# A change to a kernel

A Trainium2 kernel in Tile. Each change is traced through the code before it is run; then its result is given, and at the end why.

## The inputs

From the reference program:

~~~python
kernel_name = 'mk_conv_seq_d2_conv_nchw512_64207e'
def setup_inputs(seed: int = 0):
    np.random.seed(seed)
    _w = jnp.asarray
    def _rec_inputs():
        import jax
        import jax.numpy as jnp
        _gk = jax.random.key(seed)
        x = -0.0002928 + 1 * jax.random.normal(jax.random.fold_in(_gk, 1), (8, 512, 32, 32), jnp.float32)
        return x
    x = _rec_inputs()
    def _L0_conv_setup():
        import jax, jax.numpy as jnp
        import numpy as np
        GROUPS = 8
        N_HEADS = 8
        EPS = 1e-05
        key = jax.random.key(seed)
        ks = jax.random.split(key, 3)
        B, C, H, W = (8, 512, 32, 32)
        x = jax.random.normal(ks[0], (B, C, H, W), dtype=jnp.float32)
        qkv_w = jax.random.normal(ks[1], (3 * C, C), dtype=jnp.float32) * (1.0 / np.sqrt(C))
        proj_w = jax.random.normal(ks[2], (C, C), dtype=jnp.float32) * (1.0 / np.sqrt(C))
        return {'x': x, 'norm_gamma': jnp.ones((C,), jnp.float32), 'norm_beta': jnp.zeros((C,), jnp.float32), 'qkv_w': qkv_w, 'qkv_b': jnp.zeros((3 * C,), jnp.float32), 'proj_w': proj_w, 'proj_b': jnp.zeros((C,), jnp.float32)}
    _L0_conv_all = _L0_conv_setup()
    _L0_conv_in = {k: v for k, v in _L0_conv_all.items() if k in ('norm_gamma', 'norm_beta', 'qkv_w', 'qkv_b', 'proj_w', 'proj_b', )}
    del _L0_conv_all
    def _L1_conv_setup():
        import jax, jax.numpy as jnp
        import numpy as np
        EPS = 1e-05
        GROUPS = 8
        NUM_HEADS = 8
        def _group_norm(x, w, b):
            B, C, H, W = x.shape
            xg = x.reshape(B, GROUPS, -1)
            mean = xg.mean(axis=-1, keepdims=True)
            var = xg.var(axis=-1, keepdims=True)
            xn = ((xg - mean) * jax.lax.rsqrt(var + EPS)).reshape(B, C, H, W)
            return xn * w[None, :, None, None] + b[None, :, None, None]
        key = jax.random.key(seed)
        ks = jax.random.split(key, 6)
        C = 512
        s = 1.0 / np.sqrt(C)
        return {'x': jax.random.normal(ks[0], (8, C, 32, 32), dtype=jnp.float32), 'gn_w': jnp.ones((C,), jnp.float32), 'gn_b': jnp.zeros((C,), jnp.float32), 'wq': jax.random.normal(ks[1], (C, C), jnp.float32) * s, 'bq': jnp.zeros((C,), jnp.float32), 'wk': jax.random.normal(ks[2], (C, C), jnp.float32) * s, 'bk': jnp.zeros((C,), jnp.float32), 'wv': jax.random.normal(ks[3], (C, C), jnp.float32) * s, 'bv': jnp.zeros((C,), jnp.float32), 'wp': jax.random.normal(ks[4], (C, C), jnp.float32) * s, 'bp': jnp.zeros((C,), jnp.float32)}
    _L1_conv_all = _L1_conv_setup()
    _L1_conv_in = {k: v for k, v in _L1_conv_all.items() if k in ('gn_w', 'gn_b', 'wq', 'bq', 'wk', 'bk', 'wv', 'bv', 'wp', 'bp', )}
    del _L1_conv_all
    return {
        "x": x,
        "L0_conv_norm_gamma": _L0_conv_in["norm_gamma"],
        "L0_conv_norm_beta": _L0_conv_in["norm_beta"],
        "L0_conv_qkv_w": _L0_conv_in["qkv_w"],
        "L0_conv_qkv_b": _L0_conv_in["qkv_b"],
        "L0_conv_proj_w": _L0_conv_in["proj_w"],
        "L0_conv_proj_b": _L0_conv_in["proj_b"],
        "L1_conv_gn_w": _L1_conv_in["gn_w"],
        "L1_conv_gn_b": _L1_conv_in["gn_b"],
        "L1_conv_wq": _L1_conv_in["wq"],
        "L1_conv_bq": _L1_conv_in["bq"],
        "L1_conv_wk": _L1_conv_in["wk"],
        "L1_conv_bk": _L1_conv_in["bk"],
        "L1_conv_wv": _L1_conv_in["wv"],
        "L1_conv_bv": _L1_conv_in["bv"],
        "L1_conv_wp": _L1_conv_in["wp"],
        "L1_conv_bp": _L1_conv_in["bp"],
    }
~~~

## The kernel

This version passes the check below. Parts that the changes do not touch are left out, as marked.

~~~python
from collections import deque
from contextlib import ExitStack
import concourse.bass as bass
import concourse.tile as tile
from concourse import mybir
from concourse._compat import with_exitstack
from concourse.masks import make_identity
F32 = mybir.dt.float32
BF16 = mybir.dt.bfloat16
I32 = mybir.dt.int32
AF = mybir.ActivationFunctionType
ALU = mybir.AluOpType
# ... lines 13 to 15 left out
DRAM = bass.MemoryType.DRAM
P = 128
B, C, H, W = 8, 512, 32, 32
# ... lines 19 to 24 left out
NC = C // P
NT = S // P
HALF = S // 2
# ... lines 28 to 31 left out
LEAD = 2
RP = 32
NQ = P // RP
CH = C // 2
A11, S3, A12, A22, S1, S2, S4 = range(7)
NW = 7
K, V, Q, O = range(4)
FACTOR = {1: A11, 2: A12, 3: S4, 4: A22, 5: S1, 6: S2, 7: S3}
ORDER = (1, 5, 6, 2, 7, 3, 4)
OUTER = (1, 2, 6, 5, 7, 3, 4)
LAST_ORDER = (1, 5, 6, 7, 2, 3, 4)
QT = HALF // 2
RING = 6
# ... lines 45 to 53 stand in the diff
        at = layer * NVEC + which + cc
        return self.vec_sb[:, at : at + 1]
def make_constants(nc, const, env, vecs):
    env.vec_sb = const.tile([P, 2 * NVEC], F32, name="vec_sb")
# ... lines 58 to 61 left out
    for g in range(P // gsize):
        sl = slice(g * gsize, (g + 1) * gsize)
# ... lines 64 to 70 left out
):
    nc = tc.nc
    xpool = ctx.enter_context(tc.tile_pool(name="xpool", bufs=2))
    acts = ctx.enter_context(tc.tile_pool(name="acts", bufs=1))
    epool = ctx.enter_context(tc.tile_pool(name="epool", bufs=PARTS + RING))
    apool = ctx.enter_context(tc.tile_pool(name="apool", bufs=2))
    small = ctx.enter_context(tc.tile_pool(name="small", bufs=2))
    dram = ctx.enter_context(tc.tile_pool(name="dram", bufs=2, space=DRAM))
    wdram = ctx.enter_context(tc.tile_pool(name="wdram", bufs=1, space=DRAM))
    ps, turns = {}, [0]
    out_bias = acts.tile([P, 2, NC], F32, name="out_bias")
    out_step = acts.tile([P, 2, 2], F32, name="out_step")
    bias_step = acts.tile([P, 2, 2, 2], F32, name="bias_step")
    lmax = acts.tile([RP, 2, RP], F32, name="lmax")
    nc.gpsimd.memset(lmax, 1.0)
    rmax = acts.tile([RP, 2, RP], F32, name="rmax")
    nc.gpsimd.memset(rmax, 1.0)
    jobs = [(b0 + i, layer) for b0 in range(0, B, 2) for layer in range(2) for i in range(2)]
    xs = {}
    todo = []
    clock = [0.0]
    def later(delay, fn):
        todo.append((clock[0] + delay, fn))
    def advance(us):
        clock[0] += us
        due = sorted((t for t in todo if t[0] <= clock[0]), key=lambda t: t[0])
        for t in due:
            todo.remove(t)
            t[1]()
    def banks(half, use):
        if half in ps:
            ps.pop(half)[0].__exit__(None, None, None)
        turns[0] += 1
        guard = tc.tile_pool(
            name=f"ps{half}_{turns[0]}", bufs=2 if use == "two" else 1, space=PSUM,
            side=("left", "right")[half], reuse_waits="tile",
        )
        ps[half] = (guard, guard.__enter__())
# ... lines 109 to 112 left out
    def raw_block(layer, which, i, j):
        if which == O:
            w, at = wp[layer], 0
        else:
            w, at = wqkv[layer], {Q: 0, K: C, V: 2 * C}[which]
        cols = slice(at + i * CH, at + (i + 1) * CH)
        return w[j * CH : (j + 1) * CH, cols].rearrange("(cc p) o -> p cc o", p=P)
    factors, deep, begins = {}, {}, []
    def load_blocks(w, layer, which):
        for i in range(2):
            for j in range(2):
                nc.sync.dma_start(w[:, 2 * j + i], raw_block(layer, which, i, j))
    def factor(w, part):
        if part == 0:
            nc.vector.tensor_add(w[:, S1], w[:, S3], w[:, A22])
        elif part == 1:
            nc.vector.tensor_sub(w[:, S2], w[:, S1], w[:, A11])
        elif part == 2:
            nc.vector.tensor_sub(w[:, S3], w[:, A11], w[:, S3])
        else:
# ... lines 133 to 143 stand in the diff
        if not plan or len(held) == RING:
            return
        key = plan.popleft()
        n, which, o = key
        layer = jobs[n][1]
        w = epool.tile([P, NW, P], F32, tag="e", name=f"w_{which}_{n}_{o}")
        held[key] = w
        if (which, layer, o) in deep:
            nc.sync.dma_start(w, deep[which, layer, o])
        else:
            if o in BLOCK:
                src = raw_block(layer, which, *BLOCK[o])
            else:
                src = factors[which, layer][:, FACTOR[o]]
            nc.sync.dma_start(wide(w), src)
            if which != V:
                raw.add(key)
    def prepare(key):
# ... lines 162 to 164 left out
        n, which, o = key
        w = held[key]
        for part in range(4):
            factor(w, part)
# ... lines 169 to 191 stand in the diff
    def wide(w):
        return w.rearrange("p a b -> p (a b)")[:, : 2 * CH].rearrange("p (cc o) -> p cc o", cc=2)
    def x_tile(b):
        xs[b] = xpool.tile([P, NC, S], F32, tag="x", name=f"x_{b}")
        return xs[b]
    def load_x(b):
        for cc in range(NC):
            nc.sync.dma_start(xs[b][:, cc, :], x[b, cc * P : (cc + 1) * P, :])
    class Norm:
        def __init__(self, n):
            b, layer = jobs[n]
# ... lines 203 to 229 left out
        def sums_alone(self, cc):
            off, mv = self.off[:, cc : cc + 1], self.mv[:, cc, :]
            def first():
# ... lines 233 to 235 left out
            return first, lambda: nc.vector.tensor_scalar(mv, mv, 1.0 / S, None, ALU.mult)
# ... lines 237 to 244 left out
        def groups(self):
# ... lines 246 to 257 left out
            for h in range(2):
                src = dg[h * NC : (h + 1) * NC].rearrange("c k -> (c k)").unsqueeze(0)
# ... lines 260 to 263 left out
        def factors(self, chunks):
# ... lines 265 to 269 left out
        def apply(self, cc, cols=slice(0, S), scalar=True):
            to_, x, one = xn[0][:, cc, cols], xs[self.b][:, cc, cols], slice(cc, cc + 1)
# ... lines 272 to 279 left out
        def by_products(self, c, half, tag):
            dev = small.tile([P, 1], F32, tag="dev", name=f"dev_{c}", bufs=2)
            one = slice(c, c + 1)
            mean, mul, off = self.mr[:, one, 0], self.mul[:, one], self.off[:, one]
            box = []
# ... lines 285 to 306 left out
    def norm_steps(n):
# ... lines 308 to 310 left out
        def factors():
# ... lines 312 to 322 left out
        steps = [norm.groups, factors] + [lambda cc=cc: norm.apply(cc) for cc in range(NC)]
# ... lines 324 to 384 left out
    def half_phase(n, which, group, order):
        steps = []
        begins.clear()
        for i in range(2):
            by = {b: bank(i, b, f"{b}_{which}_{n}_{i}") for b in ("zyuv", "uvzy")[i]}
            product, put5, put, begin = group(i)
# ... lines 391 to 394 left out
        for o in order:
            key = (n, which, o)
            turns = (1, 0) if o == order[-1] and n > 0 else (0, 1)
            def first(o=o, i=turns[0]):
# ... lines 399 to 407 left out
    def v_phase(n, order, first=None):
        vt[0] = acts.tile([P, NT, C], F32, tag="v", name=f"v_{n}")
        dst, src = vt[0], xn[0]
        def group(i):
            s5 = epool.tile([P, 2, HALF], F32, tag="e", name=f"s5_{n}_{i}")[:, 0, :]
            begun = []
            def one(o, ps, ti, cc, start):
# ... lines 415 to 432 left out
            def put(oh, sh, ps):
                t0 = sh * NT // 2 + 2 * i
                to_ = dst[:, t0 : t0 + 2, oh * CH : (oh + 1) * CH]
                if sh == 0:
                    nc.scalar.copy(to_, tokens(ps))
                else:
                    nc.vector.tensor_add(to_, tokens(ps), tokens(s5))
            return product, lambda ps: nc.scalar.copy(s5, ps), put, begin
        return half_phase(n, V, group, order)
    def sums_of_four(r, slots):
        def blk(a, b):
            return r[:, a, b * QT : (b + 1) * QT]
        def first():
# ... lines 446 to 450 left out
        return first, second
    class OutputSums:
        def __init__(self, n):
            self.n, self.src, self.at = n, qt[0], {}
        def steps(self, c):
            def first():
# ... lines 457 to 460 left out
                elif c == 3:
                    slots = []
                    for i in range(2):
                        t = apool.tile([P, HALF], F32, tag="px", name=f"os_{n}_{c}_{i}")
# ... lines 465 to 473 left out
                self.pair = sums_of_four(right(self.src, to[0], OUTER[c]), slots)
                self.pair[0]()
            return [first, lambda: self.pair[1]()]
    def deep_phases(n, extra, outs=None, early=()):
        dst = {}
        with_v = n >= DEEP_V
        kinds = ((V,) if with_v else ()) + ((O,) if outs else ()) + (K, Q)
        chains = [(which, o) for which in kinds for o in (OUTER_V if which == V else OUTER)]
# ... lines 482 to 488 stand in the diff
                if key in holds:
                    holds[key] -= 1
                    if holds[key] == 0:
                        del holds[key]
        def p_tile(key, name, uses):
            while len(holds) >= PARTS:
                assert values or outer
                next_work(len(chains), True)
            holds[key] = uses
            return epool.tile([P, 2, HALF], F32, tag="e", name=name)
        def spend(us):
# ... lines 500 to 516 stand in the diff
            elif extra and extra[0][0] <= c - base and room > 0.65:
                us, fn = 0.65, extra.popleft()[1]
            else:
                return False
            fn()
            spend(us)
            return True
        def pump(c, limit):
            while free_at[0] < clock[0] + AHEAD and next_work(c, limit=limit):
                pass
# ... lines 527 to 534 stand in the diff
                (0.0, 20.0, 2, 0.7, c2[1]), (0.0, 21.5, 3, 0.75, c3[0]), (0.0, 22.5, 3, 0.7, c3[1]),
                (0.0, 25.5, 4, 1.14, combined[1]), (0.0, 27.5, 4, 0.75, c4[0]),
                (0.0, 28.5, 4, 0.7, c4[1]), (27.0, 30.5, 5, 0.75, c5[0]), (27.0, 31.5, 5, 0.7, c5[1]),
                (0.0, 33.0, 6, 1.14, combined[2]), (31.0, 34.5, 6, 0.75, c6[0]),
                (31.0, 35.5, 6, 0.7, c6[1]),
            ):
# ... lines 541 to 547 stand in the diff
            return dst[which][:, 2 * oh : 2 * oh + 2, sh * HALF : (sh + 1) * HALF]
        def begin(c):
            which, o = chains[c]
            m = job(which)
            b, layer = jobs[m]
            if o == OUTER[0] and which in (K, Q):
                name = "k" if which == K else "q"
                dst[which] = acts.tile([P, NC, S], F32, tag=name, name=f"{name}_{n}")
                (kt if which == K else qt)[0] = dst[which]
            if c + 2 < len(chains):
                ahead, oo = chains[c + 2]
                prepare((job(ahead), ahead, oo))
            if which == O and not with_v and c in (3, 4):
                soon.extend(outs.steps(c + 2))
            if which == O:
                while any(for_ <= c - base for _, _, for_, _, _ in planned):
                    planned.popleft()[-1]()
            if which == V and c == 1:
                vt[0] = acts.tile([P, NT, C], F32, tag="v", name=f"v_{n}")
            if which == O or o not in PLACE:
                uses = {1: 2, 6: 2, 5: 2, 7: 2}.get(o, 1) if which == O else 2 if o == 1 else 1
                e = p_tile((which, o), f"p_{n}_{c}", uses)
                if which == V:
                    e = e.rearrange("p a (b c) -> p (a b) c", b=2)
# ... lines 572 to 577 stand in the diff
            ends = c + 1 == len(chains)
            names = "yvzu" if ends else ("vyuz", "zyuv")[(c // 2) % 2]
            z, y, u, w = (bank(half, b, f"{b}d_{n}_{c}")[:, :QT] for b in names)
            if which == O:
                r = right(outs.src, to[0], o)
# ... lines 583 to 595 left out
            def bias(oo):
# ... lines 597 to 599 left out
                if which == O:
# ... lines 601 to 604 left out
                if o == 3:
                    return bias_step[:, layer, int(which == Q), oo : oo + 1]
                return env.vec(layer, BK if which == K else BQ, oc)
            def product(i, ps, start):
                if which == V:
                    for ti in range(2):
                        tokens = slice(ti * P, (ti + 1) * P)
                        nc.tensor.matmul(
                            ps[:, tokens], moving[i][:, tokens], lhs[:, FACTOR[i], :],
# ... lines 614 to 616 left out
                nc.tensor.matmul(
                    ps, lhs[:, FACTOR[i], :], moving[i], start=start, stop=True,
                    skip_group_check=True,
                )
            def put(oo, ph, ps):
                if which == V:
                    nc.scalar.copy(
                        e[:, 2 * ph : 2 * ph + 2, oo * P : (oo + 1) * P],
                        ps.rearrange("p (t c) -> p t c", t=2),
                    )
                    return
                to_ = e[:, oo, ph * QT : (ph + 1) * QT]
                b = bias(oo)
                if ph == 0:
                    if b is None:
                        nc.scalar.copy(to_, ps)
                    else:
                        nc.scalar.activation(to_, ps, AF.Identity, bias=b)
                elif ends and oo == 1:
                    nc.scalar.activation(to_, ps, AF.Identity, bias=b)
                    nc.vector.tensor_add(to_, to_, s5)
                elif b is None:
                    nc.vector.tensor_add(to_, ps, s5)
                else:
                    nc.vector.scalar_tensor_tensor(to_, ps, b, s5, ALU.add, ALU.add)
            return chain(product, lambda ps: nc.scalar.copy(s5, ps), put, z, y, u, w)
        def end(c):
            which, o = chains[c]
            m = job(which)
            used((m, which, o))
            def p(k):
                return tiles[which, k]
            def add(to_, a, b, frees):
# ... lines 650 to 658 stand in the diff
                def plus(to_, a):
# ... lines 660 to 670 stand in the diff
                    4: ((7, 4),),
                }.get(o, ()):
                    plus(*step)
                return
            if which == O:
                b, layer = jobs[m]
                xt = xs[b]
                def more(oh, sh, part, moved=False):
                    cols = slice(sh * HALF, (sh + 1) * HALF)
                    to_ = xt[:, 2 * oh : 2 * oh + 2, cols]
                    def go():
                        if moved:
                            nc.gpsimd.dma_start(to_, p(part), accum_op=ALU.add)
                        else:
                            nc.vector.tensor_add(to_, to_, p(part))
                        let_go((which, part))
                        parts[oh, sh] -= 1
                        waiting[oh, sh] -= 1
                        if layer == 1 and parts[oh, sh] == 0:
                            rows = slice(oh * CH, (oh + 1) * CH)
                            later(8.0 if moved else 2.0, lambda: nc.sync.dma_start(
# ... lines 692 to 697 stand in the diff
                        go()
                    else:
                        outer.append(go)
                        free.append(go)
                if o == 1:
                    more(0, 0, 1, m > 0)
                elif o == 2:
                    more(0, 0, 2, True)
                elif o == 6:
                    add(p(6), p(6), p(1), 1)
                    more(0, 1, 6)
                elif o == 5:
                    more(0, 1, 5)
                    more(1, 1, 5, m in (0, 2))
                elif o == 7:
# ... lines 713 to 715 left out
                elif o == 3:
                    more(0, 1, 3, True)
                elif o == 4:
# ... lines 719 to 722 left out
            }.get(o, ()):
                add(p(to_), p(to_), p(a), a)
        live, parts = {}, {(0, 0): 2, (0, 1): 3, (1, 1): 2, (1, 0): 2}
        waiting, free = dict.fromkeys(parts, 0), []
        soon, outer = deque(early), deque()
        def thunk(i, c, j):
            def go():
                if with_v and not began:
                    began.append(clock[0])
                    free_at[0] = clock[0] + TAIL
# ... lines 733 to 736 left out
                if with_v:
                    if chains[c][0] != V and order[j] in (7, 3):
                        spend(0.38)
                    pump(c, limits[i] and clock[0] + limits[i])
                elif order[j] in (7, 3):
                    if soon:
                        soon.popleft()()
                    elif outer:
                        outer.popleft()()
                        while outer and outer[0] in free:
                            outer.popleft()()
                    elif extra and extra[0][0] <= c:
                        extra.popleft()[1]()
                if j == 6:
                    end(c)
                    if c + 1 == len(chains):
                        while outer:
                            outer.popleft()()
                        assert not values and not planned
                advance(takes(c))
            return go
        def takes(c):
            return 0.446 if chains[c][0] == V else 0.432
        for which, o in chains[:2]:
            prepare((job(which), which, o))
        at = sorted((7 * c + 2 * j, c, j) for c in range(len(chains)) for j in range(7))
        at = [(c, j) for _, c, j in at]
        c = len(chains) - 1
        at[-10:] = [
            (c, 0), (c - 1, 4), (c, 1), (c, 2), (c - 1, 5), (c - 1, 6), (c, 3), (c, 4), (c, 5), (c, 6)
# ... lines 767 to 773 stand in the diff
            limits.append(limit)
            if chains[c][0] != V and (LAST_ORDER if c + 1 == len(chains) else ORDER)[j] == 7:
                limit = takes(c) + SLACK
            if limit is not None:
                limit += takes(c)
        limits.reverse()
        return [thunk(i, c, j) for i, (c, j) in enumerate(at)], plan_sums
    def last_weights(n):
        w = acts.tile([P, NW, 2, CH], F32, tag="deep", name="w_last")
        nc.sync.dma_start(w, factors[O, jobs[n][1]])
        return w
    def last_right(sh, o):
        at = slice(sh * QT, (sh + 1) * QT)
# ... lines 787 to 791 left out
    def last_sums(sh):
        def start():
            if sh == 0:
                tx[0] = acts.tile([P, 3, 2, HALF], F32, tag="t", name="t_last")
            nc.vector.tensor_sub(last_right(sh, 5), last_right(sh, 7), last_right(sh, 1))
# ... lines 797 to 803 left out
    def last_proj(n, w, sh):
        b, layer = jobs[n]
        xt = xs[b]
        by = {t: bank(sh, t, f"{t}_last_{sh}") for t in ("zyuv", "uvzy")[sh]}
        z, y, u, w5 = (by[t] for t in "zyuv")
        def product(o, ps, start):
            r = last_right(sh, o)
            for oc in range(2):
                for cc in range(2):
                    nc.tensor.matmul(
                        ps[:, oc * QT : (oc + 1) * QT],
                        w[:, FACTOR[o], cc, oc * P : (oc + 1) * P], r[:, cc, :],
# ... lines 816 to 826 left out
        def put(oh, ph, ps):
            to_ = quarter(oh, ph)
            for a in range(2):
                oc = 2 * oh + a
                nc.vector.scalar_tensor_tensor(
                    to_[:, a], chunks(ps)[:, a], out_bias[:, layer, oc : oc + 1], to_[:, a],
                    ALU.add, ALU.add,
                )
                nc.sync.dma_start(
                    out[b, oc * P : (oc + 1) * P, sh * HALF + ph * QT : sh * HALF + (ph + 1) * QT],
                    to_[:, a],
                )
# ... lines 839 to 842 left out
    class Attention:
# ... lines 844 to 852 left out
        def scores(self, i, tag="sc"):
            n, q, k = self.n, self.q, self.k
            groups, steps, es = self.groups, self.steps, self.es
# ... lines 856 to 871 left out
        def add(self, i):
            g, kc = self.steps[i]
            first = 2 * self.pairs(g)
# ... lines 875 to 893 left out
        def values(self, i):
            n, v = self.n, self.v
            groups, steps, es, po = self.groups, self.steps, self.es, self.po
# ... lines 897 to 915 left out
        def take(self, g, middle=None):
            n, q = self.n, self.q
            hp, sh = self.groups[g]
            to_ = q[:, hp, sh * HALF : (sh + 1) * HALF]
            p = self.po.pop(g)
            px = apool.tile([P, HALF], F32, tag="px", name=f"px_{n}_{g}")
            nc.scalar.copy(px, p[:, 0, :])
            if middle is None:
                nc.vector.tensor_add(to_, p[:, 1, :], px)
                return
            middle()
            py = apool.tile([P, HALF], F32, tag="px", name=f"py_{n}_{g}")
            nc.scalar.copy(py, p[:, 1, :])
            nc.vector.tensor_add(to_, py, px)
        def reduce(self, g):
# ... lines 931 to 934 left out
            nc.vector.tensor_reduce(
                self.r[:, 0, m, :], self.acc.pop(g).rearrange("p j (b e) -> p (j b) e", e=RP), AX.X,
# ... lines 937 to 940 left out
            before = self.groups[g - 1]
# ... lines 942 to 945 left out
            r, first = self.r, slice(0, RP)
            ends = g + 1 == len(self.groups)
            lt = small.tile([RP, 2, RP], F32, tag="lt", name=f"lt_{n}_{g}", bufs=1)
            ri = small.tile([P, 2, 2, RP // 2], F32, tag="ri", name=f"ri_{n}_{g}", bufs=1)
            box = []
            def gather():
                for i in range(1, NQ):
                    src, to_ = r[i * RP : (i + 1) * RP, 0], r[first, i]
                    if ends:
                        nc.vector.tensor_copy(to_, src)
                    else:
                        nc.sync.dma_start(to_, src)
            def invert():
                inv = ri[first].rearrange("p m j b -> p m (j b)")
                nc.vector.tensor_reduce(lt, r[first].rearrange("p a m b -> p m b a"), AX.X, ALU.add)
                nc.vector.reciprocal(inv, lt)
                box.append(apool.tile([P, 2, HALF], F32, tag="rb", name=f"rb_{n}_{g}", bufs=1))
                if ends:
                    for i in range(1, NQ):
                        nc.vector.tensor_copy(
                            ri[i * RP : (i + 1) * RP, :, 0, :], ri[first, :, i * RP // HD, :]
                        )
                else:
# ... lines 969 to 973 left out
                    for j in range(2):
                        nc.sync.dma_start(
                            box[0][j * HD : (j + 1) * HD],
# ... lines 977 to 980 left out
            def spread():
                if ends:
                    nc.vector.transpose(
                        box[0].rearrange("p m (b e) -> p m b e", e=RP),
                        ri[:, :, 0, :].unsqueeze(3).to_broadcast([P, 2, RP // 2, RP]),
# ... lines 986 to 995 stand in the diff
            self.values(0)
            if 2 in chores:
                chores[2]()
# ... lines 999 to 1006 stand in the diff
                    self.add_pair(i - LEAD)
# ... lines 1008 to 1016 stand in the diff
                if i in chores:
                    chores[i]()
                advance(1.71)
# ... lines 1020 to 1030 left out
    def sums(n):
        def start():
            tx[0] = acts.tile([P, 3, 2, HALF], F32, tag="t", name=f"t_{n}")
            combine(xn[0], tx[0], 0)
        return [start] + [lambda part=part: combine(xn[0], tx[0], part) for part in (1, 2, 3)]
    def out_combines(n, outs):
        def start():
            to[0] = acts.tile([P, 4, 2, HALF], F32, tag="k", name=f"to_{n}")
            combine(outs.src, to[0], 0)
        def part(i):
            return lambda: combine(outs.src, to[0], i)
        return start, [part(i) for i in (1, 2, 3)]
    def out_sums(n, outs):
        start, parts = out_combines(n, outs)
        c0, c1, c2, c3, c4 = (outs.steps(c) for c in range(5))
        steps = c0 + [start] + c3 + c1 + [parts[0]] + c2 + [parts[1]] + c4 + [parts[2]]
        times = (0.1, 1.0, 2.5, 4.5, 5.5, 6.5, 7.5, 8.6, 14.0, 15.8, 16.5, 17.5, 19.2, 21.0)
        for at, step in zip(times, steps):
            later(at, step)
    def deep_steps(n):
        made = []
        def sums_(part, direct):
            if not made:
                made.append(True)
                d = acts.tile([P, 4, 7, QT], F32, tag="deep", name=f"deep_{n}")
                deep_x[0], deep_t[0] = d[:, :, :4, :], d[:, :, 4:, :]
            inner_sums(part, direct)
        return [
            lambda part=part, direct=direct: sums_(part, direct)
            for direct in (True, False) for part in range(4)
        ]
    def extend_plan(n):
        plan.extend((n, V, o) for o in (OUTER_V if n >= DEEP_V else ORDER))
        plan.extend((n - 1, O, o) for o in (OUTER if n >= DEEP_V else ORDER))
        plan.extend((n, which, o) for which in (K, Q) for o in OUTER)
    def make_out_bias(layer):
        rows, bvb = [], []
        def load():
            bvb.append(apool.tile([P, C], F32, tag="px", name=f"bvb_{layer}"))
            nc.sync.dma_start(bvb[0], bv[layer : layer + 1, :].to_broadcast([P, C]))
            for i in range(2):
                rows.append(apool.tile([P, 2, HALF], F32, tag="acc", name=f"rows_{layer}_{i}"))
                nc.sync.dma_start(
                    rows[i],
                    wrows[layer][i * CH : (i + 1) * CH].rearrange("(oc p) c -> p oc c", p=P),
                )
        def add_up(oc):
            r = rows[oc // 2][:, oc % 2, :]
            nc.vector.scalar_tensor_tensor(
                r, r, 1.0, bvb[0], ALU.mult, ALU.mult,
                accum_out=out_bias[:, layer, oc : oc + 1],
            )
            if oc == NC - 1:
                a0 = layer * NVEC + BP
                nc.vector.tensor_add(
                    out_bias[:, layer, :], out_bias[:, layer, :], env.vec_sb[:, a0 : a0 + NC]
                )
                nc.vector.tensor_sub(
# ... lines 1089 to 1109 stand in the diff
    def idle_products(half, tag, name, cols=HALF):
        nc.tensor.matmul(
            bank(half, tag, name)[:, :cols], env.blk,
            env.blk.unsqueeze(1).to_broadcast([P, HALF // P, P])[:, : cols // P],
# ... lines 1114 to 1122 left out
    def load_chunk(cc):
        for sh in range(2):
            cols = slice(sh * HALF, (sh + 1) * HALF)
            nc.sync.dma_start(xs[0][:, cc, cols], x[0, cc * P : (cc + 1) * P, cols])
    def load_block(w, which, i, j):
        nc.sync.dma_start(w[:, 2 * j + i], raw_block(0, which, i, j))
    v0 = acts.tile([P, NW, 2, CH], F32, tag="q", name="raw_v0")
    k0 = acts.tile([P, NW, 2, CH], F32, tag="k", name="raw_k0")
    q0 = x_tile(1).rearrange("p a s -> p (a s)")[:, : NW * 2 * CH].rearrange(
        "p (w c o) -> p w c o", w=NW, c=2
# ... lines 1133 to 1136 left out
    load_block(v0, V, 0, 0)
    load_chunk(2)
    load_chunk(3)
    for i, j in ((1, 0), (1, 1), (0, 1)):
        load_block(v0, V, i, j)
    load_blocks(k0, 0, K)
    load_blocks(q0, 0, Q)
    norm = Norm(0)
    xn[0] = acts.tile([P, NC, S], F32, tag="xn", name="xn_0")
    tx[0] = acts.tile([P, 3, 2, HALF], F32, tag="t", name="t_0")
    first = v_phase(0, (1, 5, 2, 6, 7, 3, 4), v0)
    quarter1, quarter2 = slice(0, QT), slice(QT, HALF)
    left, right_ = slice(0, HALF), slice(HALF, S)
# ... lines 1150 to 1155 left out
        for _ in range(2):
# ... lines 1157 to 1218 left out
    first[4]()
    combine(xn[0], tx[0], 1)
    factor(k0, 0)
    factor(v0, 2)
    first[5]()
    combine(xn[0], tx[0], 2)
    for part in (1, 2, 3):
        factor(k0, part)
    factor(v0, 3)
    combine(xn[0], tx[0], 3)
    store_factors(k0, 0, K)
    for layer in range(2):
        for i, which in enumerate((BK, BQ)):
# ... lines 1232 to 1236 left out
    def first_plan():
        plan.extend((0, which, o) for which in (K, Q) for o in OUTER)
        for _ in range(RING):
            fetch()
    for i, step in enumerate(deep_steps(0)):
        later(0.2 + 1.7 * i if i < 4 else 5.2 + 1.7 * i, step)
    later(5.0, first_plan)
    later(21.0, lambda: store_factors(v0, 0, V))
    for thunk in first[6:-1]:
        thunk()
    advance(0.0)
    rest = first[-1:]
    extra = deque((0, lambda part=part: factor(q0, part)) for part in range(4))
    extra.append((1, lambda: store_factors(q0, 0, Q)))
    load, bias_steps = make_out_bias(0)
    extra.append((6, load))
    extra.extend((9, fn) for fn in bias_steps)
    reads, steps = norm_steps(1)
    for n in range(-1, len(jobs)):
        last = n + 1 == len(jobs)
        outs = None
        if n >= 0:
            chores = {}
            def put(i, fn):
                while i in chores:
                    i += 1
                chores[i] = fn
            if last:
                w = last_weights(n)
# ... lines 1266 to 1277 stand in the diff
                if n == 0:
                    for i, fn in zip((3, 3, 4, 5, 6, 8, 10, 11, 12, 13, 15), reads):
                        put(i, fn)
                    at = (22, 30, 34, 35, 37, 38, 41, 44, 47, 50)
                elif n >= DEEP_V:
                    for i, fn in enumerate(reads):
                        put(3 + i, fn)
                    at = (18, 25, 26, 28, 30, 31, 33, 35, 37, 39)
                elif n + 1 == DEEP_V:
                    at = (10, 19, 22, 24, 26, 28, 30, 32, 35, 38)
                for i, fn in zip(at, steps + sums(n + 1)):
# ... lines 1289 to 1295 stand in the diff
                        put(at, fn)
                def begin_plan():
                    extend_plan(n + 1)
# ... lines 1299 to 1327 stand in the diff
                att.scores(0)
                att.scores(1)
                banks(1, "two")
                att.scores(2, "po")
                continue
            att.run(chores)
            banks(0, "one")
            banks(1, "one")
            if last:
                for i, fn in enumerate(last_sums(1)):
                    later(7.0 + 0.8 * i, fn)
                later(13.0, judge)
# ... lines 1340 to 1344 left out
            first = v_phase(n + 1, ORDER)
            for thunk in first[:-1]:
                thunk()
            rest = first[-1:]
# ... lines 1349 to 1358 stand in the diff
                    extra.extend((15, fn) for fn in reads)
        both, _ = deep_phases(n + 1, extra, outs, deep_first[:4] if outs else ())
        both[0]()
        rest[0]()
        if n < 0:
            later(22.0, lambda: load_x(1))
        for thunk in both[1:]:
            thunk()
        banks(0, "two")
        att = Attention(n + 1)
        att.scores(0)
        att.scores(1)
        banks(1, "two")
        att.scores(2, "po")
    for half in (1, 0):
        ps.pop(half)[0].__exit__(None, None, None)
# ... lines 1375 to 1378 left out
):
# ... lines 1380 to 1383 left out
    xpool = ctx.enter_context(tc.tile_pool(name="gx", bufs=1))
    acts = ctx.enter_context(tc.tile_pool(name="gacts", bufs=1))
    ppool = ctx.enter_context(tc.tile_pool(name="gp", bufs=4))
    ptpool = ctx.enter_context(tc.tile_pool(name="gpt", bufs=2))
    small = ctx.enter_context(tc.tile_pool(name="gsmall", bufs=2))
# ... lines 1389 to 1403 left out
        for cc in range(NC):
# ... lines 1405 to 1424 left out
        for cc in range(NC):
# ... lines 1426 to 1524 left out
        for layer in range(2):
# ... lines 1526 to 1552 left out
def kernel(**inputs):
# ... lines 1554 to 1557 left out
    c0, c1 = "L0_conv_", "L1_conv_"
# ... lines 1559 to 1597 left out
~~~

## The check

Each version is built for the chip and then run in the instruction-level simulator with its race detector on. The run must end, and the outputs must be finite and agree with the reference within bounds. A version can fail by a data race, a semaphore race, a deadlock, NaN or inf, wrong values, a read of memory that it has not written, or a refusal by the build. The simulator fills memory that was never written with NaN and refuses most reads of bytes that still belong to an earlier tile. Tile gives a tile its slot at its first write; tiles of one tag take their slots in the order in which the code first writes them, while other ready work may be reordered; a deadlock over slots is found when the kernel is built.

## Change 1, to the kernel above

~~~diff
--- before.py
+++ after.py
@@ -45,9 +45,10 @@
 PARTS = 6
 LANDING = 5
 BLOCK = {1: (0, 0), 2: (0, 1), 4: (1, 1)}
-AHEAD, TAIL, SLACK = 0.8, 12.0, 1.3
+AHEAD, TAIL, SLACK, BEHIND = 0.8, 12.0, 1.3, 1.2
 PLACE = {2: (0, 0), 6: (0, 1), 5: (1, 1), 7: (1, 0)}
-DEEP_V = 3
+DEEP_V = 2
+ROUNDS = {0: ((O, 0), (K, 1)), 1: ((V, 1), (Q, 1)), 2: ((O, 1),), 3: ((V, 0),)}
 OUTER_V = (1, 6, 7, 2, 3, 5, 4)
 class Env:
     def vec(self, layer, which, cc):
@@ -133,11 +134,8 @@
             nc.vector.tensor_sub(w[:, S4], w[:, A12], w[:, S2])
     def store_factors(w, layer, which):
         keep = wdram.tile([P, NW, 2, CH], F32, name=f"keep_{which}_{layer}")
-        if (which, layer) == (O, 1):
-            nc.sync.dma_start(keep, w)
-        else:
-            for s in (slice(S1, NW), slice(S3, S3 + 1)):
-                nc.sync.dma_start(keep[:, s], w[:, s])
+        for s in (slice(S1, NW), slice(S3, S3 + 1)):
+            nc.sync.dma_start(keep[:, s], w[:, s])
         factors[which, layer] = keep
     plan, held, raw = deque(), {}, set()
     def fetch():
@@ -169,23 +167,36 @@
         keep = wdram.tile([P, NW, P], F32, name=f"deep_{which}_{jobs[n][1]}_{o}")
         deep[which, jobs[n][1], o] = keep
         later(1.0, lambda: nc.sync.dma_start(keep, w))
-    def deep_values(layer):
-        box = {}
-        def load(o):
-            w = epool.tile([P, NW, P], F32, tag="e", name=f"w_values_{layer}_{o}")
-            box[o] = w
-            src = (
-                raw_block(layer, V, *BLOCK[o]) if o in BLOCK else factors[V, layer][:, FACTOR[o]]
-            )
-            nc.sync.dma_start(wide(w), src)
-        def make(o):
-            w = box.pop(o)
-            for part in range(4):
-                factor(w, part)
-            keep = wdram.tile([P, NW, P], F32, name=f"deep_{V}_{layer}_{o}")
-            deep[V, layer, o] = keep
-            later(1.0, lambda: nc.sync.dma_start(keep, w))
-        return load, make
+    def deep_round(which, layer):
+        box = []
+        def start():
+            t = acts.tile([P, NW, NW, P], F32, tag="deep", name=f"round_{which}_{layer}")
+            box.append(t)
+            for i in range(2):
+                for j in range(2):
+                    nc.sync.dma_start(
+                        t[:, 2 * j + i, 0:4, :].rearrange("p (cc h) o -> p cc (h o)", cc=2),
+                        raw_block(layer, which, i, j),
+                    )
+        def outer_(part):
+            factor(box[0][:, :, 0:4, :], part)
+            if part == 3 and (which, layer) == (O, 1):
+                keep = wdram.tile([P, NW, 2, CH], F32, name=f"keep_{which}_{layer}")
+                nc.sync.dma_start(
+                    keep.rearrange("p f c o -> p f (c o)"),
+                    box[0][:, :, 0:4, :].rearrange("p f a o -> p f (a o)"),
+                )
+                factors[which, layer] = keep
+        def inner(part):
+            factor(box[0].rearrange("p f a o -> p a f o"), part)
+        def store():
+            keep = wdram.tile([P, NW, NW, P], F32, name=f"deep_{which}_{layer}")
+            nc.sync.dma_start(keep, box[0])
+            for o in OUTER:
+                deep[which, layer, o] = keep[:, FACTOR[o]]
+        steps = [lambda part=part: outer_(part) for part in range(4)]
+        steps += [lambda part=part: inner(part) for part in range(4)]
+        return [start] + steps + [store]
     def used(key):
         del held[key]
         later(2.5, fetch)
@@ -482,7 +493,7 @@
         base = len(OUTER) if with_v else 0
         tiles = {}
         values, planned = deque(), deque()
-        began, free_at = [], [0.0]
+        began, free_at, ready = [], [0.0], {}
         holds = {}
         def let_go(*keys):
             for key in keys:
@@ -500,17 +511,20 @@
             free_at[0] = max(free_at[0], clock[0]) + us
         def next_work(c, forced=False, limit=None):
             now = clock[0] - began[0] if began else 0.0
-            room = 9.9 if limit is None else limit - max(free_at[0], clock[0])
+            start = max(free_at[0], clock[0])
+            room = 9.9 if limit is None else limit - start
+            if forced:
+                start = 1e9
             if planned and planned[0][1] <= now and not forced:
                 _, _, _, us, fn = planned.popleft()
             elif values:
-                if values[0][0] > room:
+                if values[0][0] > room or ready[values[0][1]] > start:
                     return False
                 us, fn = values.popleft()
             elif planned and planned[0][0] <= now and not forced:
                 _, _, _, us, fn = planned.popleft()
             elif outer:
-                if room < 1.22 and outer[0] not in free:
+                if outer[0] not in free and (room < 1.22 or ready.get(outer[0], 0.0) > start):
                     return False
                 fn = outer.popleft()
                 us = 0.0 if fn in free else 1.22
@@ -527,8 +541,8 @@
         def plan_sums():
             start, combined = out_combines(n - 1, outs)
             c0, c1, c2, c3, c4, c5, c6 = (outs.steps(c) for c in range(7))
-            later(0.1, c0[0])
-            later(1.0, c0[1])
+            later(4.4, c0[0])
+            later(5.0, c0[1])
             for since, by, for_, us, fn in (
                 (0.0, 13.5, 2, 1.14, start), (0.0, 15.0, 1, 0.75, c1[0]), (0.0, 16.0, 1, 0.7, c1[1]),
                 (0.0, 17.5, 2, 1.14, combined[0]), (0.0, 19.0, 2, 0.75, c2[0]),
@@ -541,7 +555,7 @@
                 planned.append((since, by, for_, us, fn))
         def job(which):
             return n - 1 if which == O else n
-        fives = {}
+        fives, unread = {}, []
         def quarter(which, oh, sh):
             if which == V:
                 return vt[0][:, 4 * sh : 4 * sh + 4, oh * CH : (oh + 1) * CH]
@@ -572,6 +586,8 @@
             else:
                 e = quarter(which, *PLACE[o])
             tiles[which, o] = e
+            while unread and unread[0] <= c - 3:
+                next_work(c, True)
             s5 = small.tile([P, QT], F32, tag="s5", name=f"s5_{n}_{c}", bufs=3)
             fives[which, o] = s5
             half = (c + len(chains)) % 2
@@ -650,9 +666,11 @@
                 def go():
                     nc.vector.tensor_add(to_, a, b)
                     let_go((which, frees))
+                ready[go] = clock[0] + BEHIND
                 outer.append(go)
             if which == V:
                 def add_five():
+                    unread.remove(c)
                     to_ = p(o)[:, 2:4, :].rearrange("p t (o c) -> p t o c", o=2)
                     five = fives[V, o].rearrange("p (t c) -> p t c", t=2).unsqueeze(2)
                     nc.vector.tensor_add(to_, to_, five.to_broadcast([P, 2, 2, P]))
@@ -660,11 +678,14 @@
                     def go():
                         nc.vector.tensor_add(p(to_), p(to_), p(a))
                         let_go((V, a))
+                    ready[go] = clock[0] + BEHIND
                     values.append((1.22, go))
+                unread.append(c)
                 if c < 2:
                     add_five()
                     spend(0.72)
                 else:
+                    ready[add_five] = clock[0] + BEHIND
                     values.append((0.72, add_five))
                 for step in {
                     6: ((6, 1),), 7: ((7, 6),), 2: ((2, 1),), 3: ((6, 3),), 5: ((6, 5), (5, 7)),
@@ -692,6 +713,7 @@
                                 out[b, rows, cols].rearrange("(c p) s -> p c s", p=P), to_
                             ))
                     waiting[oh, sh] += 1
+                    ready[go] = clock[0] + BEHIND
                     if not moved:
                         outer.append(go)
                     elif waiting[oh, sh] == 1:
@@ -767,7 +789,7 @@
         ]
         if with_v:
             at[:11] = [
-                (0, 0), (0, 1), (0, 2), (0, 3), (0, 4), (1, 0), (0, 5), (1, 1), (0, 6), (1, 2), (1, 3)
+                (0, 0), (0, 1), (1, 0), (0, 2), (1, 1), (0, 3), (1, 2), (0, 4), (0, 5), (1, 3), (0, 6)
             ]
         limits, limit = [], None
         for c, j in reversed(at):
@@ -986,10 +1008,10 @@
                     )
             def normalise():
                 nc.vector.tensor_mul(place, place, box[0])
-            times = (0.0, 0.2, 2.0, 4.0) if ends else (0.0, 7.6, 7.7, 16.2)
+            times = (0.0, 0.2, 4.2, 5.5) if ends else (0.0, 7.6, 7.7, 16.2)
             for at, step in zip(times, (gather, invert, spread, normalise)):
                 later(at, step)
-        def run(self, chores, between=None, middle=None):
+        def run(self, chores, taken=False):
             steps = self.steps
             self.add(1)
             self.add(2)
@@ -999,8 +1021,6 @@
             for i in range(3, len(steps) + LEAD):
                 if i < len(steps):
                     self.scores(i)
-                if i - LEAD == len(steps) - 1 and between:
-                    between()
                 self.values(i - LEAD)
                 g, kc = steps[i - LEAD]
                 if kc % 2 == 1 and kc < 2 * self.pairs(g):
@@ -1008,9 +1028,8 @@
                 if i in self.due:
                     self.due.pop(i)()
                 if kc == NT - 1:
-                    if middle and g + 1 == len(self.groups):
+                    if taken and g + 1 == len(self.groups):
                         self.reduce(g)
-                        self.take(g, middle)
                     else:
                         self.finish(g)
                     advance(0.85)
@@ -1089,21 +1108,6 @@
                     out_step[:, layer, :], out_bias[:, layer, 0:2], out_bias[:, layer, 2:4]
                 )
         return load, [lambda oc=oc: add_up(oc) for oc in range(NC)]
-    def first_factors(put, which_layers):
-        box = []
-        def start():
-            box.append(acts.tile([P, 2, NW, 2, CH], F32, tag="deep", name=f"raw_{len(factors)}"))
-            for i, (which, layer) in enumerate(which_layers):
-                load_blocks(box[0][:, i], layer, which)
-        put(2, start)
-        at = 9
-        for i, (which, layer) in enumerate(which_layers):
-            for part in range(4):
-                at += 3
-                put(at, lambda i=i, part=part: factor(box[0][:, i], part))
-            put(at + 1, lambda i=i, which=which, layer=layer: store_factors(
-                box[0][:, i], layer, which
-            ))
     deep_x, deep_t = [None], [None]
     banks(0, "one")
     banks(1, "one")
@@ -1266,12 +1270,12 @@
                 for i, fn in enumerate(last_sums(0)):
                     put(49 + 3 * i, fn)
             else:
-                if n == 0:
-                    first_factors(put, [(O, 0), (V, 1)])
-                elif n == 1:
-                    first_factors(put, [(K, 1), (Q, 1)])
-                elif n == 2:
-                    first_factors(put, [(O, 1)])
+                for at, made in zip((2, 25), ROUNDS.get(n, ())):
+                    first, *made, store = deep_round(*made)
+                    put(at, first)
+                    for i, fn in enumerate(made):
+                        put(at + 4 + i, fn)
+                    put(at + 12, store)
                 for i, (_, fn) in enumerate(extra):
                     put(2 + i, fn)
                 at = (10, 19, 22, 24, 26, 28, 36, 39, 42, 45)
@@ -1289,7 +1293,8 @@
                     put(i, fn)
                 deep_first = deep_steps(n + 1)
                 if n + 1 >= DEEP_V:
-                    for at, fn in zip((41, 43, 45, 47, 49, 51, 53, 55), deep_first):
+                    late = (49, 50, 51, 53, 54, 55, 57, 58)
+                    for at, fn in zip(late if n == 1 else (41, 43, 45, 47, 49, 51, 53, 55), deep_first):
                         put(at, fn)
                 else:
                     for at, fn in zip((52, 54, 57, 59), deep_first[4:]):
@@ -1299,29 +1304,26 @@
                     for _ in range(RING):
                         fetch()
                 put(61 if n + 1 < DEEP_V else 56, begin_plan)
-                if DEEP_V - 1 <= n <= DEEP_V:
-                    load, make = deep_values(jobs[n + 1][1])
-                    for i, o in enumerate(OUTER_V):
-                        put(23 + 4 * i, lambda o=o: load(o))
-                        put(29 + 4 * i, lambda o=o: make(o))
             assert max(chores, default=0) < NT * len(att.groups)
             if n + 1 >= DEEP_V and not last:
                 outs = OutputSums(n)
                 ahead = deque()
                 if jobs[n][1] == 1 and jobs[n][0] + 2 < B:
                     ahead.append((11, lambda b=jobs[n][0] + 2: (x_tile(b), load_x(b))))
+                if n == 1:
+                    load, bias_steps = make_out_bias(1)
+                    ahead.append((8, load))
+                    ahead.extend((11, fn) for fn in bias_steps)
                 both, plan_sums = deep_phases(n + 1, ahead, outs)
-                def between():
-                    banks(0, "one")
-                    both[0]()
-                    both[1]()
-                att.run(chores, between, both[2])
+                att.run(chores, True)
                 extra = ahead
                 plan_sums()
-                banks(1, "one")
+                banks(0, "one")
                 if n + 2 < len(jobs):
                     reads, steps = norm_steps(n + 2)
-                for thunk in both[3:]:
+                att.take(len(att.groups) - 1, both[0])
+                banks(1, "one")
+                for thunk in both[1:]:
                     thunk()
                 banks(0, "two")
                 att = Attention(n + 1)
@@ -1349,10 +1351,6 @@
             extra = deque()
             if jobs[n][1] == 1 and jobs[n][0] + 2 < B:
                 extra.append((11, lambda b=jobs[n][0] + 2: (x_tile(b), load_x(b))))
-            if n == 1:
-                load, bias_steps = make_out_bias(1)
-                extra.append((8, load))
-                extra.extend((11, fn) for fn in bias_steps)
             if n + 2 < len(jobs):
                 reads, steps = norm_steps(n + 2)
                 if n + 2 <= DEEP_V:
~~~

### Trace

1. Inventory, in diff order.
   - Constants: `BEHIND`, `DEEP_V = 2`, table `ROUNDS`.
   - `store_factors` loses its full-store branch.
   - `deep_values` becomes `deep_round` (SBUF tag "deep", DRAM tiles `deep_*` and `keep_*`).
   - `ready` gates `values` and `outer`, and c0 moves to 4.4 and 5.0.
   - `unread` guards tag "s5".
   - The first 11 thunks are reordered.
   - Last-pair times become (0, 0.2, 4.2, 5.5).
   - `run` gets `taken`, and the last `take` moves after it.
   - Chores, `late` slots and `make_out_bias(1)` move.

2. `deep_round` shapes. The tile is [P,7,7,128] F32 = 25088 bytes. The tag already holds `deep_{n}` at 4·7·256·4 = 28672 bytes, so the slot does not grow. The load writes `t[:, 2*j+i, 0:4, :]` as [P,2,256] from a `raw_block` of [P,2,256]. Index a = 2·cc + h, which is what `wide` gives, and 2j+i matches `load_blocks`. Outer factors act on [P,4,128]. Inner ones act on "p a f o" views of [P,7,128], after all seven f are written. That fills a = 4..6, so the full store in `store` reads no unwritten byte. These operands are fp32 SBUF views on VectorE.

3. Does the (O,1) copy survive? `keep` is stored from a = 0..3 after outer part 3. Inner part 2 then overwrites a = 1. Both are tracked accesses to one tile, so the write waits for the DMA. `last_weights` reads `factors[O, 1]` as [P,7,2,256], and "(c o)" is 512 on both sides.

4. Is each weight there before its fetch? Jobs are (0,0),(1,0),(0,1),(1,1),...
   - Attention 0 makes (O,0) and (K,1). `deep_phases(1)` needs (O,0).
   - Attention 1 makes (V,1) and (Q,1). `extend_plan(2)` at slot 56 follows the stores at 14 and 37.
   - Attention 2 makes (O,1) before plan 3.
   - Attention 3 makes (V,0) before job 4, which is layer 0.
   - Job 1's V still uses `factors[V, 0]`, stored by `later(21.0, ...)`.

   All seven o are put in `deep`, so `factors[V, 1]` is never read.

5. Chore slots. Each round takes 2, 6..13, 14 or 25, 29..36, 37. At n=1 the norm and sum steps start from (10,19,...,38). 10 moves to 15 or later, 30 to 38, 32 to 39, 35 to 40 and 38 to 41, a little later with extras. `put` keeps their order, and all stay below 49. `late` is 49..58 and `begin_plan` takes 56, so the bound of 64 holds. At n=0 reads spill to about 22 and `groups` takes the next free slot, still after them. `deep_2` is first written after the round store at 37, which closes slot reuse. The name `first` is overwritten by a callable, but its list was last used before the loop and is assigned again by `v_phase`.

6. Norm reads for job 2. `n + 2 <= DEEP_V` holds at n=0, so they go to the extras of `deep_phases(1)` at c ≥ 15, past O's chains 0..6. For job 3, `n >= DEEP_V` puts them in attention 2. Neither is dropped or duplicated.

7. PSUM at the handover. `run(chores, True)` issues all value products and `reduce`, not `take`. `banks(0, "one")` replaces half 0. `take` reads `po`, which sits in half 1, and its middle is thunk (0,0) with half (0+28)%2 = 0. `banks(1, "one")` comes only after `take`. The list then runs (0,1),(1,0), so half 1 is first used in its new pool. The eleven entries are a permutation of (0,0..6),(1,0..3), each chain rising. `vt[0]` is replaced at begin(1), after every `values`.

8. Can `normalise` run before `take`, or c0 before `normalise`? From the last `reduce` the clock advances 0.85 + 1.71 = 2.56. `normalise` is due at 5.5, so 2.94 later. `take` spans one thunk of 0.446 and finishes first. c0 at 4.4 follows `normalise`, so the order is right.

9. The undeepened path at n=0 keeps `out_sums`, with c0 at 0.1 and 1.0 and `start` at 2.5, while `normalise` moved from about 1.44 to 2.94. The call site is left out; taken at the end of `run`, `start` now precedes `normalise`. Does it read the last pair? `last_sums(0)` at chores 49 and up reads the first column half during attention, so in the last job the groups go sh-major and the last pair is the lower right quarter; at n=0 the last pair lies in the lower quarters too. `start` is followed by c3, whose `OUTER[3]` is 5, before `parts[0]`. So part 0 supplies factor 5's operand, which fits the difference of the two upper quarters. c1 takes o=2. The next combine is at 8.6. This closes by inference, since `combine` is not printed; `last_sums(1)` at 7.0 is also after 2.94.

10. `ready` and forced work. Every `values.append` is preceded by a `ready` entry; `outer` uses `.get` with a default. Forced calls set `start = 1e9`, so the loop in `p_tile` always pops something. In `begin(5)`, if chain 2's `add_five` is pending, it is in `values`, and FIFO pops reach it and `unread.remove(c)`. It is then read before s5 of chain 5 takes the slot of chain 2. For c < 2 the append and removal are immediate.

11. `make_out_bias(1)` now starts at c − 7 ≥ 8. The `px` tiles of c3 served O's chain base+3 and are finished. `rows` fills both "acc" slots; could `add_up` slip past the next attention's `acc`? Four items of 0.65 have chains 18..27, roughly 30 us, with room above 0.65 away from step 7. `out_bias` layer 1 is first needed by job 2's O, in `deep_phases(3)`.

12. Output stores against `x_tile(2)`. The extra runs only when `outer` is empty and c − base ≥ 11, about 9.9 us after O ends, against a store delay of 8. A 1.2 us gate shifts this slightly; the queue is FIFO. The exact backlog depends on left-out lines.

13. Forecast. No fault follows from the printed lines. The riskiest new access is the delayed last-pair `normalise` against the output sums. In the deep path `later(4.4, c0[0])` closes it, and at n=0 the order of `start`, c3 and `parts[0]` does. A pass is expected, with wrong values as the main residual risk.

Verdict before the run: it passes the check (chance of passing: 82 in 100).

### Result

The version passed the check.

## Why change 1 passed

A near version deadlocked:

~~~text
DeadlockException: Deadlock detected!
Tile x_2_5594 (needed by I-5595, InstDMACopy from kernel.py::210) is waiting for a slot of tag 'x' of pool 'xpool' (bufs=2); all of that tag's slots are held by x_0_106, x_1_109.
Tile round_3_1_4123 (needed by I-4124, InstDMACopy from kernel.py::177) is waiting for a slot of tag 'deep' of pool 'acts' (bufs=1); all of that tag's slots are held by deep_2_3093.
Tile bvb_1_3885 (needed by I-3886, InstDMACopy from kernel.py::1085) is waiting for a slot of tag 'px' of pool 'apool' (bufs=2); all of that tag's slots are held by os_1_3_0_3579, os_1_3_1_3580.
[cut]
~~~

From that version to this one:

~~~diff
--- before.py
+++ after.py
@@ -556,5 +556,5 @@
         def job(which):
             return n - 1 if which == O else n
-        fives = {}
+        fives, unread = {}, []
         def quarter(which, oh, sh):
             if which == V:
@@ -587,4 +587,6 @@
                 e = quarter(which, *PLACE[o])
             tiles[which, o] = e
+            while unread and unread[0] <= c - 3:
+                next_work(c, True)
             s5 = small.tile([P, QT], F32, tag="s5", name=f"s5_{n}_{c}", bufs=3)
             fives[which, o] = s5
@@ -669,4 +671,5 @@
             if which == V:
                 def add_five():
+                    unread.remove(c)
                     to_ = p(o)[:, 2:4, :].rearrange("p t (o c) -> p t o c", o=2)
                     five = fives[V, o].rearrange("p (t c) -> p t c", t=2).unsqueeze(2)
@@ -678,4 +681,5 @@
                     ready[go] = clock[0] + BEHIND
                     values.append((1.22, go))
+                unread.append(c)
                 if c < 2:
                     add_five()
~~~

The easiest place to break was tag "s5" with `bufs=3`. With `bufs=3`, the s5 tile of chain c can be written only once one of the three before it is released, and for V chains 2 to 6 the last reader, `add_five`, sits in `values`. The new test `ready[values[0][1]] > start` can hold it back, as can `room`. If chain 4's `add_five` is still queued when chain 7, an O chain, writes its s5 tile and its `put` reads that tile on VectorE, the code puts that read before the reader of the first of the four tiles, so in VectorE's written order that `add_five` cannot run and the slot is never released.

The line `while unread and unread[0] <= c - 3:` with `next_work(c, True)` prevents this. Forced mode skips both `planned` branches, sets `room` to 9.9 through the default limit and `start` to 1e9, so each call pops the FIFO head. `unread.remove(c)` then ends the loop before `small.tile` for s5.

The near version lacked exactly these lines and deadlocked. Its printed waits (x_2, round_3_1, bvb_1) name no s5 tile. `os_1_3_0` and `os_1_3_1` belong to `OutputSums(1)`, used in `deep_phases(2)`, the first V-deep phase here. Those waits are likely downstream, with the s5 wait in the cut part. The slot rule comes from Tile's stated behaviour, and the count of three from the code.

On a chip. No chip run of this version is shown, and a pass in the simulator leaves that open.

The trace in hindsight. The forecast was right. Step 10's guard decided it: each pending `add_five`, chain 2's before chain 5's s5 tile and chain 4's before chain 7's among them, is forced out of `values` before the s5 tile three chains later is written. Recounted, 5 − 3 = 2, and chains 0 and 1 remove themselves at once. The pass settles, for the build and simulator, step 9's inference about the unprinted `combine`, step 11's question about the "acc" slots, and step 12's backlog. Step 7's placement of `po` in half 1 and step 5's slots with leftover extras also rested partly on left-out lines. Step 10 treated the guard as one check among many. The near run shows that the build deadlocks without it.

To carry over. When a change lets queued work be postponed, find each tile that this work still reads; if all slots of its tag are held and work ahead of it on its engine needs a later tile of that tag, check that it is forced out first.
